# A change to a kernel

A Trainium2 kernel in raw Bass. Each change is traced through the code before it is run; then its result is given, and at the end why.

## The inputs

The reference program's inputs, by name, type and shape:

~~~text
x: float32 [16, 256, 512]
ctx_1024: float32 [16, 256, 256]
fside_BxSx2_0: float32 [16, 256, 2]
g_xattn: float32 [1]
g_ffn: float32 [1]
L0_xattn_Wq: float32 [512, 512]
L0_xattn_Wkv: float32 [256, 1024]
L0_xattn_Wout: float32 [512, 512]
L0_xattn_bout: float32 [512]
L0_ffn_gate_w: float32 [512, 8]
L0_ffn_up_w: float32 [512, 2048]
L0_ffn_down_w: float32 [2048, 512]
L0_ffn_expert_weight: float32 [512, 512]
L0_ffn_ln_gamma: float32 [512]
L0_ffn_ln_beta: float32 [512]
~~~

## The kernel

This version passes the check below. Parts that the changes do not touch are left out, as marked.

~~~python
from contextlib import ExitStack
import numpy as np
import concourse.bass as bass
from concourse import mybir
from concourse.alu_op_type import AluOpType as ALU
F32 = mybir.dt.float32
F32R = mybir.dt.float32r
ACT = mybir.ActivationFunctionType
AX = mybir.AxisListType
P = 128
B, S, D = 16, 256, 512
CD = 256
NH, HD = 32, 16
# ... lines 14 to 16 left out
POS = 2
HALF = HD // POS // 2
ANG = POS * HALF
TT = S // P
KC = D // P
CC = CD // P
NT = B * TT
STEPS = NH // 2
GROUPS = NH // 4
SCALE = 1.0 / float(np.sqrt(HD))
MC = INTER // P
BLK = 512
NB = B * S // BLK
UT = BLK // P
INC = 16
Q_PARTS = (0, 1, 0)
K_PARTS = (0, 0, 1)
ROWS_A = 3 * HD
# ... lines 35 to 55 stand in the diff
    return not isinstance(b, int) or 0 <= b < B
def flamingo_gated(nc, x, ctxT, posT, g_x, g_f, wq, wkv, wout, bout, gate, up, down, wexp, gamma, beta, out):
    xt_d = x.rearrange("b (t p) d -> (b t) p d", p=P)
    out_d = out.rearrange("b (t p) d -> (b t) p d", p=P)
    ctx_d = ctxT.rearrange("b (c p) s -> b p c s", p=P)
    qk_d = [[[nc.dram_tensor(f"{x}T_{'hl'[part]}_{par}", [D, S], F32, kind="Internal").ap() for part in range(2)]
             for x in "qk"] for par in range(2)]
    x1_d = nc.dram_tensor("x1_scratch", [NT, P, D], F32, kind="Internal").ap()
    with ExitStack() as stack:
# ... lines 65 to 71 left out
        pP = bank("pP", [P, 512])
        pM = bank("pM", [P, 512])
        pT = bank("pT", [P, 512])
        acc = [pA[:, 0, :], pA[:, 1, :], pB[:, 0, :], pB[:, 1, :]]
        pU = [pO[:, :], pP[:, :]]
        pE = pM[:, :]
        pX = pT[:, :]
# ... lines 79 to 89 left out
        def sb1(name, shape, dt=F32):
            return first.enter_context(nc.sbuf_tensor(name, shape, dt))
        wq_s = [sb1(f"wq{i}", [P, KC, D], F32R) for i in range(2)]
        wk_s = [sb1(f"wk{i}", [P, CC, D], F32R) for i in range(2)]
        wv_s = [sb1(f"wv{i}", [P, CC, D], F32R) for i in range(2)]
        wo_s = [sb1(f"wo{i}", [P, KC, D], F32R) for i in range(2)]
        st_q = [sb1(f"stq{i}", [P, STEPS, S], F32R) for i in range(2)]
        st_k = [sb1(f"stk{i}", [P, STEPS, S], F32R) for i in range(2)]
        qT = [sb1(f"qT{i}", [P, KC, S], F32R) for i in range(2)]
        kT = [sb1(f"kT{i}", [P, KC, S], F32R) for i in range(2)]
        probs = sb1("probs", [P, 4, 2, TT, S])
        v_s = [sb1(f"v{i}", [P, TT, NH, HD + 1]) for i in range(2)]
        ctx_raw = sb1("ctx_raw", [P, CC, S])
        ctx_s = [[sb1(f"ctx{i}{j}", [P, CC, S], F32R) for j in range(2)] for i in range(2)]
        xin = [sb1(f"xin{i}", [P, D]) for i in range(2)]
        xn = sb1("xn", [P, D])
        xnT = [sb1(f"xnT{i}", [P, KC, P], F32R) for i in range(2)]
        rot = {"Q": sb1("rot_q", [P, D]), "K": sb1("rot_k", [P, D])}
        rot2 = sb1("rot2", [P, D])
# ... lines 109 to 115 stand in the diff
        gbout = sb1("gbout", [P, D])
        mneg = [sb1(f"mneg{i}", [P, TT, NH]) for i in range(2)]
# ... lines 118 to 127 stand in the diff
            return second.enter_context(nc.sbuf_tensor(name, shape, dt))
        up_s = [sb2(f"up{i}", [P, KC, INTER], F32R) for i in range(2)]
        dn_s = [sb2(f"dn{i}", [P, MC, D], F32R) for i in range(2)]
        ex_s = [sb2(f"ex{i}", [P, KC, D], F32R) for i in range(2)]
        gt_s = [sb2(f"gt{i}", [P, KC, NEXP], F32R) for i in range(2)]
        gt_raw = sb2("gt_raw", [P, KC, NEXP])
        fT = [[sb2(f"fT{i}{j}", [P, KC, BLK], F32R) for j in range(2)] for i in range(2)]
        relu = [sb2(f"relu{i}", [P, BLK]) for i in range(2)]
        hid = [[sb2(f"hid{i}{j}", [P, BLK], F32R) for j in range(2)] for i in range(2)]
        fx = sb2("fx", [P, D])
        fres = sb2("fres", [P, D])
        y_s = sb2("y_s", [P, UT, D])
        g_gamma = sb2("g_gamma", [P, D])
        g_beta = sb2("g_beta", [P, D])
# ... lines 142 to 161 left out
        ctx_in = sem("ctx_in")
        ctx_split = sem("ctx_split")
# ... lines 164 to 168 left out
        p_done = sem("p_done")
# ... lines 170 to 176 left out
        m_done = sem("m_done")
# ... lines 178 to 183 left out
        av_taken = sem("av_taken")
        t_done = sem("t_done")
# ... lines 186 to 190 left out
        x1_made = sem("x1_made")
        x1_out = [sem(f"x1_out{t}") for t in range(2)]
# ... lines 193 to 218 left out
        for c in range(KC):
            chunks.append((wq[c * P:(c + 1) * P, :], wq_s, c))
        for c in range(CC):
            chunks.append((wkv[c * P:(c + 1) * P, 0:D], wk_s, c))
        for c in range(CC):
            chunks.append((wkv[c * P:(c + 1) * P, D:2 * D], wv_s, c))
        for c in range(KC):
            chunks.append((wout[c * P:(c + 1) * P, :], wo_s, c))
# ... lines 227 to 229 left out
        for m in range(MC):
            ffn_chunks += [("up", m), ("dn", m)]
            if m >= 7 and m < 7 + KC:
                ffn_chunks.append(("ex", m - 7))
        chunk_no = {key: W1 + k for k, key in enumerate(ffn_chunks)}
# ... lines 235 to 237 left out
        def ffn_chunk(key):
            kind, m = key
            if kind == "up":
                return up_d[:, :, m * P:(m + 1) * P], [w[:, :, m * P:(m + 1) * P] for w in up_s]
            if kind == "dn":
                return down[m * P:(m + 1) * P, :], [w[:, m, :] for w in dn_s]
            return wexp[m * P:(m + 1) * P, :], [w[:, m, :] for w in ex_s]
        def raw2(k, key):
            r = y_s[:, k % 4, :]
            return r.rearrange("p (c n) -> p c n", c=KC) if key[0] == "up" else r
# ... lines 248 to 262 stand in the diff
            sp.dma_start(g_ffn[:], g_f.partition_broadcast(P)).then_inc(small_in, INC)
            sp.dma_start(gbout[:], bout.partition_broadcast(P)).then_inc(small_in, INC)
            sp.dma_start(pos_s, posT).then_inc(small_in, INC)
            for k, (src, _, _) in enumerate(chunks):
# ... lines 267 to 273 stand in the diff
                        sp.wait_ge(xn_made, n - 1)
                    alone(sp)
                    sp.dma_start(xin[t][:], xt_d[n]).then_inc(x_in[t], INC)
                if some(b):
                    sp.wait_ge(ctx_split, 2 * b)
                alone(sp)
                sp.dma_start(ctx_raw[:], ctx_d[b]).then_inc(ctx_in, INC)
            def store_turned(b, par):
                sp.wait_ge(p_taken, len(PREP_JOBS) * (b + 1))
                alone(sp)
                if some(b - 1):
                    for half in range(2):
                        sp.wait_ge(st_in[half], INC * STACK_DMAS * (b - 1))
                        alone(sp)
                for dst, src in zip(qk_d[par], (qT, kT)):
                    for part in range(2):
                        sp.dma_start(dst[part].rearrange("(c p) s -> p c s", p=P),
                                     src[part][:].bitcast(F32)).then_inc(turned_out, INC)
            def load_stacks(b, par, half):
                sp.wait_ge(turned_out, 4 * INC * (b + 1))
                alone(sp)
                if some((b - 2) * STEPS + 8 * (half + 1)):
                    sp.wait_ge(b_done, (b - 2) * STEPS + 8 * (half + 1))
                for dst, src, parts in ((st_q[par], qk_d[par][0], Q_PARTS), (st_k[par], qk_d[par][1], K_PARTS)):
                    for r, part in enumerate(parts):
                        heads = src[part].rearrange("(l q d) s -> q d l s", q=2, d=HD)
                        for q in range(2):
                            row = 64 * q + HD * r
                            sp.dma_start(dst[row:row + HD, 8 * half:8 * half + 8, :].bitcast(F32),
                                         heads[q, :, 8 * half:8 * half + 8, :]).then_inc(st_in[half], INC)
            def load_max(b, par, half):
                sp.wait_ge(m_taken, len(MID_JOBS) * b + MID_JOBS.index(f"m{half}") + 1)
                for part in range(2):
                    for q in range(2):
                        row = 64 * q + ROWS_A + part
                        sp.dma_start(st_q[par][row:row + 1, 8 * half:8 * half + 8, :].bitcast(F32),
# ... lines 310 to 319 stand in the diff
                        if some(bt):
# ... lines 321 to 342 stand in the diff
            sp.dma_start(g_beta[:], beta.partition_broadcast(P)).then_inc(f_small, INC)
            sp.dma_start(gt_raw[:], gate.rearrange("(c p) e -> p c e", p=P)).then_inc(f_small, INC)
            def load_fx(n):
                if some(n):
                    sp.wait_ge(x_done, x_job(n - 1) + 1)
                alone(sp)
                sp.dma_start(fx[:], x1_d[n]).then_inc(fx_in, INC)
# ... lines 350 to 359 left out
            def next_fx(j, u):
                sp.wait_ge(x_done, (UT + 2) * (j + 1) + u if u else (UT + 2) * j + UT)
                alone(sp)
                sp.dma_start(fx[:], x1_d[(j + 1) * UT + u]).then_inc(fx_in, INC)
            def fblock(j, first_block=False, last=False):
                if not first_block:
                    for u in range(UT):
                        n = (j - 1) * UT + u
                        sp.dma_start(fres[:], x1_d[n]).then_inc(fres_in, INC)
                        sp.wait_ge(out_made, n + 1)
                        alone(sp)
                        sp.dma_start(out_d[n], y_s[:, u, :]).then_inc(out_out[u], INC)
                if first_block:
                    for m in range(MC):
                        if m + 2 in X_AT:
                            next_fx(j, X_AT.index(m + 2))
# ... lines 376 to 381 left out
            with sp.Fori(0, (NB - 2) // 2) as trip:
                fblock(2 * trip + 1)
                fblock(2 * trip + 2)
# ... lines 385 to 389 left out
        def _(pool):
            nc.gpsimd.memset(ident[:], 0.0).then_inc(ident_made, 1)
            nc.gpsimd.memset(neg_half[:], -0.5)
            for i in range(2):
                last = nc.gpsimd.memset(v_s[i][:, :, :, HD:HD + 1], 1.0)
# ... lines 395 to 398 left out
            def inv_std(count):
                pool.wait_ge(mv_made, count)
                if some(count - 1):
                    pool.wait_ge(rstd_made, count - 1)
                alone(pool)
                nc.gpsimd.tensor_scalar_add(var_eps[:], meanvar[:, 1:2], EPS).then_inc(ve_made, 1)
                pool.wait_ge(ve_made, count)
                nc.gpsimd.tensor_tensor(rstd[:], var_eps[:], neg_half[:], ALU.pow).then_inc(rstd_made, 1)
            def rope_sum(b, name):
                r = ROPES.index(name)
# ... lines 409 to 426 stand in the diff
                    for t in range(TT):
# ... lines 428 to 437 stand in the diff
                n = j * UT + u
                ffn_inv_std(count)
                y = y_s[:, u, :]
                pool.wait_ge(z_made, n + 1)
# ... lines 442 to 458 left out
            with pool.Fori(0, (NB - 2) // 2) as trip:
                fblock(2 * trip + 1)
                fblock(2 * trip + 2)
# ... lines 462 to 465 left out
        def _(act):
            act.wait_ge(setup, 8)
            nc.scalar.activation(sin_a, ang.rearrange("p n a j -> p n (a j)"), ACT.Sin).then_inc(trig, 1)
            nc.scalar.activation(cos_a, turns.rearrange("p n a j -> p n (a j)"), ACT.Sin).then_inc(trig, 1)
# ... lines 470 to 472 left out
            for k, (_, dst, c) in enumerate(chunks):
                act.wait_ge(w_raw[k % 4], INC * (k // 4 + 1))
                nc.scalar.copy(dst[0][:, c, :], raw1[k % 4]).then_inc(w_hi, 1)
            def job(kind, name, i, par):
                if kind == "p":
                    b, par = i + 2, par % 2
                    if not within(b) or name not in PREP_SPLITS:
                        return
                    act.wait_ge(p_done, len(PREP_JOBS) * b + PREP_JOBS.index(name) + 1)
                    psum = pP[:, :].rearrange("p (c s) -> p c s", c=KC)
                    t = int(name[-1])
                    if name[0] == "X":
                        nc.scalar.copy(xnT[0][:], psum).then_inc(p_hi, 1)
                        return
                    if some(b):
                        act.wait_ge(turned_out, 4 * INC * b)
                    if name[0] == "q":
                        nc.scalar.mul(qT[0][:, :, t * P:(t + 1) * P], psum, SCALE).then_inc(p_hi, 1)
                    else:
                        nc.scalar.copy(kT[0][:, :, t * P:(t + 1) * P], psum).then_inc(p_hi, 1)
                elif kind in "mn":
                    b = i + 1 if kind == "m" else i
                    par = (par + 1) % 2 if kind == "m" else par % 2
                    if not within(b):
                        return
                    act.wait_ge(m_done, len(MID_JOBS) * b + MID_JOBS.index(name) + 1)
                    k = int(name[-1])
                    if name[0] == "V":
                        if some(b - 1):
                            act.wait_ge(av_done, GROUPS * (b - 1))
                        nc.scalar.copy(v_s[par][:, k, :, 0:HD],
                                       pM[:, :].rearrange("p (h e) -> p h e", h=NH)).then_inc(m_taken, 1)
                    else:
                        if some(2 * b + k):
# ... lines 507 to 527 stand in the diff
                        act.wait_ge(b_done, STEPS * i + s + 1)
                        if some(GROUPS * i + s // 2 - 1):
                            act.wait_ge(av_done, GROUPS * i + s // 2 - 1)
# ... lines 531 to 540 stand in the diff
            nc.scalar.copy(gt_s[0][:], gt_raw[:]).then_inc(gt_hi, 1)
            def split(key):
                k = chunk_no[key]
                act.wait_ge(w_raw[k % 4], INC * (k // 4 + 1))
                nc.scalar.copy(ffn_chunk(key)[1][0], raw2(k, key)).then_inc(w_hi, 1)
            def turned(j, par, u):
                act.wait_ge(x_done, (UT + 2) * j + u + 1)
                nc.scalar.copy(fT[par][0][:, :, u * P:(u + 1) * P],
                               pX.rearrange("p (c s) -> p c s", c=KC)).then_inc(x_hi, 1)
            def fblock(j, par, first_block=False, last=False):
                for m in range(MC):
                    a = MC * j + m
                    act.wait_ge(u_done, a + 1)
                    if some(a - 1):
# ... lines 555 to 557 left out
                    if some(a - 1):
# ... lines 559 to 563 left out
                    if not last and m in X_AT:
                        turned(j + 1, (par + 1) % 2, X_AT.index(m))
                    if m in E_AT:
                        u = E_AT.index(m)
# ... lines 568 to 571 left out
            def expert_out(j, par, u):
                act.wait_ge(e_done, UT * j + u + 1)
                act.wait_ge(route_made, j + 1)
                if isinstance(j, int) and j == 0:
# ... lines 576 to 585 left out
            with act.Fori(0, (NB - 2) // 2) as trip:
                fblock(2 * trip + 1, 1)
                fblock(2 * trip + 2, 0)
            fblock(NB - 1, 1, last=True)
        @block.tensor
        def _(pe):
            pe.wait_ge(ident_made, 2)
# ... lines 593 to 624 stand in the diff
                                       lambda w, c: wk_s[w][:, c, :], CC)
                    else:
# ... lines 627 to 633 stand in the diff
                    if not within(b):
                        return
                    pos = MID_JOBS.index(name)
                    k = int(name[-1])
                    if some(len(MID_JOBS) * b + pos):
                        pe.wait_ge(m_taken, len(MID_JOBS) * b + pos)
                    if name[0] == "V":
                        last = product(pM[:, :], lambda a, c: ctx_s[par][a][:, c, k * P:(k + 1) * P],
                                       lambda w, c: wv_s[w][:, c, :], CC)
                    else:
                        pe.wait_ge(max_done, STEPS * b + 8 * (k + 1))
                        for t in range(TT):
                            last = nc.tensor.transpose(pM[0:NH // 2, t * P:(t + 1) * P],
# ... lines 647 to 667 stand in the diff
                if some(STEPS * b + s):
                    pe.wait_ge(max_done, STEPS * b + s)
                for t in range(TT):
                    for q in range(2):
                        rows = slice(64 * q, 64 * q + ROWS_A)
# ... lines 673 to 675 left out
            def logits_b(b, par, s):
                if s % 8 == 0:
                    pe.wait_ge(m_in, 4 * INC * (2 * b + s // 8 + 1))
                if some(STEPS * b + s):
                    pe.wait_ge(exp_done, STEPS * b + s)
                for t in range(TT):
# ... lines 682 to 686 left out
            def times_v(b, par, g):
                pe.wait_ge(exp_done, STEPS * b + 2 * g + 2)
                if g == 0:
                    pe.wait_ge(m_taken, len(MID_JOBS) * b + V_DONE)
                if some(GROUPS * b + g):
                    pe.wait_ge(av_taken, GROUPS * b + g)
                for t in range(TT):
                    for j in range(4):
                        last = nc.tensor.matmul(pO[32 * j:32 * j + HD + 1, 0:S], v_s[par][:, t, 4 * g + j, :],
                                                probs[:, (2 * g + j // 2) % 4, j % 2, t, :],
                                                start=(t == 0), stop=(t == TT - 1))
                last.then_inc(av_done, 1)
            def iteration(i, par):
                for s in range(STEPS):
                    if within(i + 1):
                        logits_a(i + 1, (par + 1) % 2, s)
                    for item in SLOTS.get((s, 0), []):
                        job(item[0], item[2:], i, par)
                    if within(i):
                        if s >= 2 and s % 2 == 0:
                            times_v(i, par % 2, s // 2 - 1)
                        logits_b(i, par % 2, s)
                    for item in SLOTS.get((s, 1), []):
# ... lines 710 to 716 stand in the diff
                if some((UT + 2) * j + u):
                    pe.wait_ge(x_taken, (UT + 2) * j + u)
                turn(pX, lambda c: fx[:, c * P:(c + 1) * P]).then_inc(x_done, 1)
            def routing(j, par):
                pe.wait_ge(x_taken, (UT + 2) * j + UT)
                product(pX[0:NEXP, :], lambda a, c: gt_s[a][:, c, :], lambda w, c: fT[par][w][:, c, :],
                        KC).then_inc(x_done, 1)
            def routing_turned(j):
                pe.wait_ge(x_taken, (UT + 2) * j + UT + 1)
                alone(pe)
# ... lines 727 to 730 left out
            def hidden(j, par, m, first_block):
                a = MC * j + m
                if some(a - 1):
# ... lines 734 to 738 left out
                product(pU[m % 2], lambda x_, c: up_s[x_][:, c, m * P:(m + 1) * P],
                        lambda w, c: fT[par][w][:, c, :], KC).then_inc(u_done, 1)
            def shared(j, m, first_block):
                a = MC * j + m
                pe.wait_ge(hid_lo, a + 1)
                if m == 0 and some(UT * j):
# ... lines 745 to 747 left out
                for u in range(UT):
                    for k, (x_, w) in enumerate(PASSES):
# ... lines 750 to 752 left out
            def expert(j, par, u, first_block):
                if first_block:
                    pe.wait_ge(w_lo, chunk_no["ex", KC - 1] + 1)
                if some(UT * j + u):
                    pe.wait_ge(e_taken, UT * j + u)
                product(pE, lambda a, c: fT[par][a][:, c, u * P:(u + 1) * P], lambda w, c: ex_s[w][:, c, :],
                        KC).then_inc(e_done, 1)
            def fblock(j, par, first_block=False, last=False):
                for m in range(MC):
# ... lines 762 to 768 left out
                    if not last and m in X_AT:
                        turned(j + 1, X_AT.index(m))
                    if m in E_AT:
                        expert(j, par, E_AT.index(m), first_block)
# ... lines 773 to 777 left out
            with pe.Fori(0, (NB - 2) // 2) as trip:
                fblock(2 * trip + 1, 1)
                fblock(2 * trip + 2, 0)
            fblock(NB - 1, 1, last=True)
        @block.vector
        def _(dve):
# ... lines 784 to 789 left out
            for j in range(HALF):
                freq = float(np.float32(ROPE_BASE ** (-j / HALF)))
                last = nc.vector.tensor_scalar(ang[:, :, :, j], pos_s, freq, None, ALU.mult)
# ... lines 793 to 797 left out
            nc.vector.tensor_scalar(turns, ang, 1.0 / two_pi, round_to, ALU.mult, ALU.add).then_inc(setup, 1)
            dve.wait_ge(setup, 2)
            nc.vector.tensor_scalar(turns, turns, -round_to, None, ALU.add).then_inc(setup, 1)
            for k, part in enumerate((hi_pi, two_pi - hi_pi)):
                dve.wait_ge(setup, 3 + k)
                nc.vector.scalar_tensor_tensor(ang, turns, -part, ang, ALU.mult, ALU.add).then_inc(setup, 1)
            dve.wait_ge(setup, 5)
            pi = float(np.float32(3.1415925))
            nc.vector.tensor_scalar(ang, ang, pi, -pi, ALU.min, ALU.max).then_inc(setup, 1)
            dve.wait_ge(setup, 6)
            nc.vector.scalar_tensor_tensor(turns, ang, -1.0, ang, ALU.mult, ALU.min).then_inc(setup, 1)
            dve.wait_ge(setup, 7)
            nc.vector.tensor_scalar(turns, turns, float(np.pi) / 2, None, ALU.add).then_inc(setup, 1)
            dve.wait_ge(trig, 2)
            nc.vector.tensor_copy(cos_t[:, :, :, 0], cos_a)
            nc.vector.tensor_copy(cos_t[:, :, :, 1], cos_a)
            nc.vector.tensor_copy(sin_t[:, :, :, 1], sin_a)
            nc.vector.tensor_scalar(sin_t[:, :, :, 0], sin_a, -1.0, None, ALU.mult).then_inc(tables, 1)
            dve.wait_ge(gates_made, 2)
            nc.vector.tensor_scalar(gbout[:], gbout[:], g_att[:, 0:1], None, ALU.mult).then_inc(bias_made, 1)
            for k, (_, dst, c) in enumerate(chunks):
                dve.wait_ge(w_hi, k + 1)
                nc.vector.tensor_tensor(dst[1][:, c, :], raw1[k % 4], dst[0][:, c, :].bitcast(F32),
                                        ALU.subtract).then_inc(w_lo, 1)
            dve.wait_ge(tables, 1)
            def mean_var(src, count):
                if some(count - 1):
# ... lines 825 to 827 left out
                if some(count - 1):
                    dve.wait_ge(rstd_made, count - 1)
                alone(dve)
                nc.vector.bn_aggr(meanvar[:], stats[:]).then_inc(mv_made, 1)
            def normalise(dst, src, count):
                dve.wait_ge(rstd_made, count)
                return nc.vector.tensor_scalar(dst, src, meanvar[:, 0:1], rstd[:, 0:1], ALU.subtract, ALU.mult)
            def job(kind, name, i, par):
                if kind == "p":
                    b = i + 2
                    if not within(b):
                        return
                    pos = PREP_JOBS.index(name)
                    t = int(name[-1])
                    if name in PREP_SPLITS:
                        dve.wait_ge(p_hi, len(PREP_SPLITS) * b + PREP_SPLITS.index(name) + 1)
                        psum = pP[:, :].rearrange("p (c s) -> p c s", c=KC)
                        if name[0] == "X":
                            op = nc.vector.tensor_tensor(xnT[1][:], psum, xnT[0][:].bitcast(F32), ALU.subtract)
                        else:
                            src, scale = (qT, SCALE) if name[0] == "q" else (kT, 1.0)
                            cut = slice(t * P, (t + 1) * P)
                            op = nc.vector.scalar_tensor_tensor(src[1][:, :, cut], psum, scale,
                                                                src[0][:, :, cut].bitcast(F32),
                                                                ALU.mult, ALU.subtract)
                        op.then_inc(p_taken, 1)
                        return
                    dve.wait_ge(p_done, len(PREP_JOBS) * b + pos + 1)
                    n = TT * b + t
                    xv = pP[:, :].rearrange("p (h k two) -> p h k two", h=NH, two=2)
                    r = ROPES.index(name)
                    def table(a):
                        return a[:, bass.ds(n, 1), :, :].to_broadcast([P, NH, ANG, 2])
# ... lines 861 to 863 left out
                    if some(len(ROPES) * b + r):
                        dve.wait_ge(roped, len(ROPES) * b + r)
                    nc.vector.tensor_tensor(view(rot2), xv[:, :, :, ::-1], table(sin_t), ALU.mult).then_inc(p_taken, 1)
                elif kind in "mn":
                    b = i + 1 if kind == "m" else i
                    if not within(b) or name[0] == "V":
                        return
                    dve.wait_ge(m_hi, 2 * b + int(name[-1]) + 1)
# ... lines 872 to 878 stand in the diff
                    t = int(name[-1]) if name[0] != "a" or name[1] == "T" else int(name[1])
                    if name[:2] == "aT":
                        dve.wait_ge(t_hi, TT * b + t + 1)
                        nc.vector.tensor_tensor(aT[1][:], pT[:, :].rearrange("p (c s) -> p c s", c=KC),
                                                aT[0][:].bitcast(F32), ALU.subtract).then_inc(t_taken, 1)
                        return
                    dve.wait_ge(t_done, len(TAIL_JOBS) * b + pos + 1)
                    if name[0] == "O":
                        n = TT * b + t
                        dve.wait_ge(res_made, n + 1)
                        nc.vector.scalar_tensor_tensor(xres[t][:], pT[:, :], g_att[:, 0:1], xres[t][:],
                                                       ALU.mult, ALU.add).then_inc(x1_made, 1)
                        dve.wait_ge(x1_made, n + 1)
                        nc.vector.nop().then_inc(t_taken, 1)
# ... lines 893 to 916 stand in the diff
                        b = i + 1
                        dve.wait_ge(a_done, STEPS * b + s + 1)
                        nc.vector.tensor_reduce(
# ... lines 920 to 929 stand in the diff
            nc.vector.tensor_scalar(g_gamma[:], g_gamma[:], g_ffn[:, 0:1], None, ALU.mult).then_inc(gb_made, 1)
            nc.vector.tensor_scalar(g_beta[:], g_beta[:], g_ffn[:, 0:1], None, ALU.mult).then_inc(gb_made, 1)
            dve.wait_ge(gt_hi, 1)
            nc.vector.tensor_tensor(gt_s[1][:], gt_raw[:], gt_s[0][:].bitcast(F32), ALU.subtract).then_inc(gt_lo, 1)
            def split(key):
                k = chunk_no[key]
                dve.wait_ge(w_hi, k + 1)
                hi, lo = ffn_chunk(key)[1]
                nc.vector.tensor_tensor(lo, raw2(k, key), hi.bitcast(F32), ALU.subtract).then_inc(w_lo, 1)
            def norm_in(n, count):
                dve.wait_ge(fx_in, INC * (n + 1))
                mean_var(fx[:], NT + count)
                normalise(fx[:], fx[:], NT + count).then_inc(fxn_made, 1)
            def turned(j, par, u):
                dve.wait_ge(x_hi, UT * j + u + 1)
                cut = slice(u * P, (u + 1) * P)
                nc.vector.tensor_tensor(fT[par][1][:, :, cut], pX.rearrange("p (c s) -> p c s", c=KC),
                                        fT[par][0][:, :, cut].bitcast(F32), ALU.subtract).then_inc(x_taken, 1)
# ... lines 948 to 953 left out
            def norm_y(j, u, count):
                n = UT * j + u
                dve.wait_ge(y_made, n + 1)
                mean_var(y_s[:, u, :], NT + count)
                normalise(y_s[:, u, :], y_s[:, u, :], NT + count).then_inc(z_made, 1)
            def fblock(j, par, first_block=False, last=False):
# ... lines 960 to 962 left out
                for m in range(MC):
# ... lines 964 to 968 left out
                    nc.vector.tensor_tensor(hid[m % 2][1][:], r[:], hid[m % 2][0][:].bitcast(F32),
                                            ALU.subtract).then_inc(hid_lo, 1)
                    if m == 3:
# ... lines 972 to 975 left out
                        alone(dve)
# ... lines 977 to 984 left out
                    if not last and m + 1 in X_AT:
                        u = X_AT.index(m + 1)
                        norm_in(UT * (j + 1) + u, done + UT + u + 1)
                    if not last and m in X_AT:
                        turned(j + 1, (par + 1) % 2, X_AT.index(m))
# ... lines 990 to 998 left out
            with dve.Fori(0, (NB - 2) // 2) as trip:
                fblock(2 * trip + 1, 1)
                fblock(2 * trip + 2, 0)
# ... lines 1002 to 1007 left out
def kernel(**inputs):
    import concourse.bacc as bacc
    from concourse.bass_utils import run_bass_kernel_spmd
    a = {k: np.asarray(v) for k, v in inputs.items()}
    pos = a["fside_BxSx2_0"].reshape(NT, P, POS)
    arrays = {
        "x": a["x"],
        "ctxT": a["ctx_1024"].transpose(0, 2, 1),
        "posT": pos.transpose(1, 0, 2),
# ... lines 1017 to 1029 left out
    arrays = {k: np.ascontiguousarray(v) for k, v in arrays.items()}
    nc = bacc.Bacc("TRN2", target_bir_lowering=False, num_devices=1)
    args = [nc.dram_tensor(k, v.shape, mybir.dt.from_np(v.dtype), kind="ExternalInput").ap()
            for k, v in arrays.items()]
    out = nc.dram_tensor("out", (B, S, D), F32, kind="ExternalOutput").ap()
# ... lines 1035 to 1037 left out
~~~

## The check

Each version is built for the chip and then run in the instruction-level simulator with its race detector on. The run must end, and the outputs must be finite and agree with the reference within bounds. A version can fail by a data race, a semaphore race, a deadlock, NaN or inf, wrong values, a read of memory that it has not written, or a refusal by the build. The simulator fills memory that was never written with NaN and refuses most reads of bytes that still belong to an earlier tile. The race detector takes semaphore waits and drains, with what follows from them, as order. Queue order serves between TensorE's matmuls and transposes, except in the row-tile case below; on another engine it does not order a compute instruction's write after an earlier compute instruction's read, whatever the distance. It also counts as data races, when nothing orders them, two engines on one PSUM bank and 32-partition quadrant, reads included; two matmuls from different row tiles of one tiling mode into one bank and quadrant; and two Pool instructions in which different Q7 cores both read or both write the same 16 partitions, the cores being counted from each operand's start partition. A wait on an engine's compute instruction covers its earlier compute instructions. Most reads of SBUF or PSUM bytes last written under another tensor's name are refused, padding included.

## Change 1, to the kernel above

~~~diff
--- before.py
+++ after.py
@@ -35,21 +35,29 @@
 ROWS_B = ROWS_A + 2
 STACK_DMAS = 2 * len(Q_PARTS) * 2
 PASSES = ((0, 0), (1, 0), (0, 1))
-PREP_JOBS = ("X0", "Q0", "K0", "X1", "qT0", "Q1", "kT0", "K1", "qT1", "kT1")
-PREP_SPLITS = ("X0", "X1", "qT0", "kT0", "qT1", "kT1")
-ROPES = ("Q0", "K0", "Q1", "K1")
+PREP_JOBS = ("K0", "X0", "Q0", "kT0", "qT0", "X1", "Q1", "K1", "qT1", "kT1")
+PREP_SPLITS = tuple(job for job in PREP_JOBS if job[0] == "X" or job[1] == "T")
+ROPES = tuple(job for job in PREP_JOBS if job[0] in "QK")
 MID_JOBS = ("m0", "V0", "V1", "m1")
 V_DONE = MID_JOBS.index("V1") + 1
-TAIL_JOBS = ("a00", "a01", "aT0", "a10", "O0", "a11", "aT1", "O1")
+POOL_ORDER = (0, "K0", "Q0", 1, "Q1", "K1")
+TAIL_JOBS = ("a00", "a10", "a01", "a11", "aT0", "O0", "aT1", "O1")
+LN_AT = (0, 5)
+LATE = (0, 0, 0, 0, 0, 0, 0, 0, 0, 0, 0, 0, 0, 0, 0, 0)
 SLOTS = {
-    (0, 0): ["t:a00"], (0, 1): ["t:a01"], (1, 0): ["t:aT0"], (1, 1): ["t:a10", "n:m1"],
-    (2, 0): ["p:X0"], (3, 0): ["t:O0"], (3, 1): ["p:Q0"], (4, 0): ["t:a11"], (4, 1): ["p:K0"],
-    (5, 0): ["t:aT1"], (5, 1): ["p:X1"], (6, 0): ["p:qT0"], (6, 1): ["t:O1"], (7, 1): ["p:Q1"],
-    (8, 0): ["p:kT0"], (9, 0): ["p:K1"], (9, 1): ["m:m0"], (10, 0): ["m:V0"], (10, 1): ["p:qT1"],
-    (11, 0): ["p:kT1"], (12, 0): ["m:V1"],
+    (0, 1): ["p:K0"], (1, 0): ["t:a01"], (1, 1): ["p:X0"], (2, 0): ["t:a11"], (2, 1): ["p:Q0<"],
+    (3, 0): ["n:m1"], (3, 1): ["p:Q0"], (4, 0): ["t:aT0"], (4, 1): ["p:kT0"], (5, 0): ["p:qT0"],
+    (5, 1): ["t:O0<"], (6, 0): ["p:X1"], (6, 1): ["t:O0"], (7, 1): ["p:Q1<"], (8, 0): ["t:aT1"],
+    (8, 1): ["p:Q1"], (9, 0): ["m:m0"], (9, 1): ["p:K1"], (10, 0): ["p:qT1"], (10, 1): ["t:O1<"],
+    (11, 0): ["p:kT1"], (11, 1): ["t:O1"], (12, 1): ["m:V0"], (13, 0): ["h:a00"], (13, 1): ["m:V1"],
+    (14, 0): ["h:a10"],
 }
-for kind, jobs in (("p", PREP_JOBS), ("t", TAIL_JOBS), ("m", MID_JOBS[:-1]), ("n", MID_JOBS[-1:])):
-    assert [x[2:] for at in sorted(SLOTS) for x in SLOTS[at] if x[0] == kind] == list(jobs), kind
+def jobs_of(kinds):
+    return [(x[0], x[2:]) for at in sorted(SLOTS) for x in SLOTS[at] if x[0] in kinds and x[-1] != "<"]
+assert [x for _, x in jobs_of("p")] == list(PREP_JOBS)
+assert jobs_of("th") == [("t", x) for x in TAIL_JOBS[2:]] + [("h", x) for x in TAIL_JOBS[:2]]
+assert jobs_of("mn") == [("n", MID_JOBS[-1])] + [("m", x) for x in MID_JOBS[:-1]]
+CUT = [x[2:-1] for items in SLOTS.values() for x in items if x[-1] == "<"]
 def some(count):
     return not isinstance(count, int) or count > 0
 def within(b):
@@ -109,7 +117,7 @@
         cos_t = sb1("cos_t", [P, NT, ANG, 2])
         sin_t = sb1("sin_t", [P, NT, ANG, 2])
         av_s = sb1("av_s", [P, GROUPS, S])
-        attn = sb1("attn", [P, D])
+        attn = [sb1(f"attn{t}", [P, D]) for t in range(TT)]
         rden = sb1("rden", [P, NH // 2])
         aT = [sb1(f"aT{i}", [P, KC, P], F32R) for i in range(2)]
         xres = [sb1(f"xres{i}", [P, D]) for i in range(2)]
@@ -118,10 +126,10 @@
         mT = [sb1(f"mT{i}", [NH // 2, S], F32R) for i in range(2)]
         raw1 = [probs[:, k, :, :, :].rearrange("p a b s -> p (a b s)")[:, 0:D] for k in range(4)]
         pos_s = av_s[:, 0, 0:NT * POS].rearrange("p (n a) -> p n a", a=POS)
-        ang = av_s[:, 1, :].rearrange("p (n a j) -> p n a j", a=POS, j=HALF)
-        turns = av_s[:, 2, :].rearrange("p (n a j) -> p n a j", a=POS, j=HALF)
-        sin_a = av_s[:, 3, :].rearrange("p (n k) -> p n k", k=ANG)
-        cos_a = av_s[:, 4, :].rearrange("p (n k) -> p n k", k=ANG)
+        ang = av_s[:, 1, 0:NT * ANG].rearrange("p (n a j) -> p n a j", a=POS, j=HALF)
+        turns = av_s[:, 2, 0:NT * ANG].rearrange("p (n a j) -> p n a j", a=POS, j=HALF)
+        sin_a = av_s[:, 3, 0:NT * ANG].rearrange("p (n k) -> p n k", k=ANG)
+        cos_a = av_s[:, 4, 0:NT * ANG].rearrange("p (n k) -> p n k", k=ANG)
         first.close()
         second = ExitStack()
         def sb2(name, shape, dt=F32):
@@ -248,15 +256,14 @@
         def alone(eng):
             eng.sem_inc(passed, 1)
         block = stack.enter_context(nc.Block())
-        def phase1(eng, iteration, prologue):
-            for i in prologue:
+        def phase1(eng, iteration, ahead=0):
+            for i in range(-2, 2):
                 iteration(i, i)
-            with eng.Fori(0, (B - 4) // 2) as trip:
+            with eng.Fori(0, (B - 4) // 2 - ahead) as trip:
                 iteration(2 * trip + 2, 0)
                 iteration(2 * trip + 3, 1)
-            for i in range(B - 2, B + 1):
+            for i in range(B - 2 - 2 * ahead, B + 1):
                 iteration(i, i)
-        PRO = (-2, -1, 0, 1)
         @block.sync
         def _(sp):
             sp.dma_start(g_att[:], g_x.partition_broadcast(P)).then_inc(small_in, INC)
@@ -267,7 +274,7 @@
                 if k >= 4:
                     sp.wait_ge(w_lo, k - 3)
                 sp.dma_start(raw1[k % 4], src).then_inc(w_raw[k % 4], INC)
-            def load_x(b, par):
+            def load_x(b):
                 for t in range(TT):
                     n = b * TT + t
                     if some(n - 1):
@@ -310,10 +317,15 @@
                                      mT[part][q:NH // 2:2, :].bitcast(F32)).then_inc(m_in, INC)
             def iteration(i, par):
                 b2, b1, bt = i + 2, i + 1, i - 1
+                def store_x1(t):
+                    n = bt * TT + t
+                    sp.wait_ge(x1_made, n + 1)
+                    alone(sp)
+                    sp.dma_start(x1_d[n], xres[t][:]).then_inc(x1_out[t], INC)
                 if within(b1):
                     load_stacks(b1, (par + 1) % 2, 1)
-                if within(b2) and not (isinstance(i, int) and i == -2):
-                    load_x(b2, par % 2)
+                if within(i):
+                    load_max(i, par % 2, 1)
                 if within(bt):
                     for t in range(TT):
                         n = bt * TT + t
@@ -321,22 +333,19 @@
                             sp.wait_ge(x1_out[t], INC * bt)
                         alone(sp)
                         sp.dma_start(xres[t][:], xt_d[n]).then_inc(res_in[t], INC)
-                if within(i):
-                    load_max(i, par % 2, 1)
-                if within(bt):
-                    for t in range(TT):
-                        n = bt * TT + t
-                        sp.wait_ge(x1_made, n + 1)
-                        alone(sp)
-                        sp.dma_start(x1_d[n], xres[t][:]).then_inc(x1_out[t], INC)
+                    store_x1(0)
                 if within(b1):
                     load_max(b1, (par + 1) % 2, 0)
+                if within(i + 3):
+                    load_x(i + 3)
                 if within(b2):
                     store_turned(b2, par % 2)
                     load_stacks(b2, par % 2, 0)
-            load_x(0, 0)
+                if within(bt):
+                    store_x1(1)
+            load_x(0)
             sp.wait_ge(k_ones, 1)
-            phase1(sp, iteration, PRO)
+            phase1(sp, iteration, ahead=1)
             for t in range(TT):
                 sp.wait_ge(x1_out[t], INC * B)
             sp.dma_start(g_gamma[:], gamma.partition_broadcast(P)).then_inc(f_small, INC)
@@ -409,18 +418,20 @@
                 pool.wait_ge(p_taken, len(PREP_JOBS) * b + PREP_JOBS.index(name) + 1)
                 t1 = rot[name[0]]
                 nc.gpsimd.tensor_tensor(t1[:], t1[:], rot2[:], ALU.add).then_inc(roped, 1)
+            def split_ctx(b, par):
+                pool.wait_ge(ctx_in, INC * (b + 1))
+                hi, lo = ctx_s[par]
+                if some(b - 1):
+                    pool.wait_ge(m_done, len(MID_JOBS) * (b - 2) + V_DONE)
+                alone(pool)
+                nc.gpsimd.tensor_copy(hi[:], ctx_raw[:]).then_inc(ctx_split, 1)
+                pool.wait_ge(ctx_split, 2 * b + 1)
+                nc.gpsimd.tensor_tensor(lo[:], ctx_raw[:], hi[:].bitcast(F32), ALU.subtract).then_inc(ctx_split, 1)
             def iteration(i, par):
                 b2, bt = i + 2, i - 1
                 if within(b2):
-                    inv_std(b2 * TT + 1)
-                    pool.wait_ge(ctx_in, INC * (b2 + 1))
-                    hi, lo = ctx_s[par % 2]
-                    if some(b2 - 1):
-                        pool.wait_ge(m_done, len(MID_JOBS) * (b2 - 2) + V_DONE)
-                    alone(pool)
-                    nc.gpsimd.tensor_copy(hi[:], ctx_raw[:]).then_inc(ctx_split, 1)
-                    pool.wait_ge(ctx_split, 2 * b2 + 1)
-                    nc.gpsimd.tensor_tensor(lo[:], ctx_raw[:], hi[:].bitcast(F32), ALU.subtract).then_inc(ctx_split, 1)
+                    for what in POOL_ORDER[:3]:
+                        inv_std(b2 * TT + what + 1) if isinstance(what, int) else rope_sum(b2, what)
                 if within(bt):
                     if isinstance(i, int) and bt == 0:
                         pool.wait_ge(bias_made, 1)
@@ -428,10 +439,12 @@
                         pool.wait_ge(res_in[t], INC * (bt + 1))
                         nc.gpsimd.tensor_tensor(xres[t][:], xres[t][:], gbout[:], ALU.add).then_inc(res_made, 1)
                 if within(b2):
-                    inv_std(b2 * TT + 2)
-                    for name in ROPES:
-                        rope_sum(b2, name)
-            phase1(pool, iteration, PRO)
+                    for what in POOL_ORDER[3:]:
+                        inv_std(b2 * TT + what + 1) if isinstance(what, int) else rope_sum(b2, what)
+                if within(i + 3):
+                    split_ctx(i + 3, (par + 1) % 2)
+            split_ctx(0, 0)
+            phase1(pool, iteration, ahead=1)
             def ffn_inv_std(count):
                 inv_std(NT + count)
             def finish_y(j, u, count):
@@ -507,21 +520,22 @@
                             act.wait_ge(m_in, 4 * INC * (2 * b + k))
                         nc.scalar.copy(mT[0][:], pM[0:NH // 2, 0:S]).then_inc(m_hi, 1)
                 else:
-                    b = i - 1
+                    b = i - 1 if kind == "t" else i
                     if not within(b) or name[:2] != "aT":
                         return
                     act.wait_ge(t_done, len(TAIL_JOBS) * b + TAIL_JOBS.index(name) + 1)
                     nc.scalar.copy(aT[0][:], pT[:, :].rearrange("p (c s) -> p c s", c=KC)).then_inc(t_hi, 1)
             def take_av(b, g):
                 act.wait_ge(av_done, GROUPS * b + g + 1)
-                need = len(TAIL_JOBS) * (b - 1) + (4 if g < GROUPS // 2 else 6)
+                need = len(TAIL_JOBS) * (b - 1) + (2 if g < GROUPS // 2 else 4)
                 if some(need):
                     act.wait_ge(t_done, need)
                 nc.scalar.copy(av_s[:, g, :], pO[:, 0:S]).then_inc(av_taken, 1)
             def iteration(i, par):
                 for s in range(STEPS):
                     for item in SLOTS.get((s, 0), []):
-                        job(item[0], item[2:], i, par)
+                        if item[-1] != "<":
+                            job(item[0], item[2:], i, par)
                     if within(i):
                         if s >= 2 and s % 2 == 0:
                             take_av(i, s // 2 - 1)
@@ -531,10 +545,11 @@
                         nc.scalar.activation(probs[:, s % 4, :, :, :].rearrange("p a b s -> p a (b s)"),
                                              pB[:, :, :], ACT.Exp).then_inc(exp_done, 1)
                     for item in SLOTS.get((s, 1), []):
-                        job(item[0], item[2:], i, par)
+                        if item[-1] != "<":
+                            job(item[0], item[2:], i, par)
                 if within(i):
                     take_av(i, GROUPS - 1)
-            phase1(act, iteration, PRO)
+            phase1(act, iteration)
             for t in range(TT):
                 act.wait_ge(x1_out[t], INC * B)
             act.wait_ge(f_small, 3 * INC)
@@ -593,32 +608,34 @@
             pe.wait_ge(o_zeroed, 1)
             pe.wait_ge(consts_made, 1)
             pe.wait_ge(w_lo, W1)
-            def product(dst, lhs, rhs, chunks_):
-                n = 0
-                for c in range(chunks_):
+            def product(dst, lhs, rhs, chunks_, half=None):
+                low = chunks_ // 2 if half == 1 else 0
+                high = chunks_ // 2 if half == 0 else chunks_
+                for c in range(low, high):
                     for a, w in PASSES:
-                        last = nc.tensor.matmul(dst, lhs(a, c), rhs(w, c), start=(n == 0),
-                                                stop=(n == 3 * chunks_ - 1))
-                        n += 1
+                        last = nc.tensor.matmul(dst, lhs(a, c), rhs(w, c), start=(c == 0 and (a, w) == PASSES[0]),
+                                                stop=(c == chunks_ - 1 and (a, w) == PASSES[-1]))
                 return last
             def turn(dst, src):
                 for c in range(KC):
                     last = nc.tensor.transpose(dst[:, c * P:(c + 1) * P], src(c), ident[:])
                 return last
             def job(kind, name, i, par):
+                name, half = (name[:-1], 0) if name[-1] == "<" else (name, 1 if name in CUT else None)
                 if kind == "p":
                     b, par = i + 2, par % 2
                     if not within(b):
                         return
                     pos = PREP_JOBS.index(name)
-                    if some(len(PREP_JOBS) * b + pos):
+                    if half != 1 and some(len(PREP_JOBS) * b + pos):
                         pe.wait_ge(p_taken, len(PREP_JOBS) * b + pos)
                     t = int(name[-1])
                     if name[0] == "X":
                         pe.wait_ge(xn_made, TT * b + t + 1)
                         last = turn(pP, lambda c: xn[:, c * P:(c + 1) * P])
                     elif name[0] == "Q":
-                        last = product(pP[:, :], lambda a, c: xnT[a][:, c, :], lambda w, c: wq_s[w][:, c, :], KC)
+                        last = product(pP[:, :], lambda a, c: xnT[a][:, c, :], lambda w, c: wq_s[w][:, c, :], KC,
+                                       half)
                     elif name[0] == "K":
                         pe.wait_ge(ctx_split, 2 * b + 2)
                         last = product(pP[:, :], lambda a, c: ctx_s[par][a][:, c, t * P:(t + 1) * P],
@@ -627,7 +644,8 @@
                         src = rot[name[0].upper()]
                         pe.wait_ge(roped, len(ROPES) * b + ROPES.index(name[0].upper() + name[-1]) + 1)
                         last = turn(pP, lambda c: src[:, c * P:(c + 1) * P])
-                    last.then_inc(p_done, 1)
+                    if half != 0:
+                        last.then_inc(p_done, 1)
                 elif kind in "mn":
                     b = i + 1 if kind == "m" else i
                     par = (par + 1) % 2 if kind == "m" else par % 2
@@ -647,21 +665,23 @@
                                                        mneg[par][:, t, k * 16:(k + 1) * 16], ident[:])
                     last.then_inc(m_done, 1)
                 else:
-                    b = i - 1
+                    b = i - 1 if kind == "t" else i
                     if not within(b):
                         return
                     pos = TAIL_JOBS.index(name)
-                    if some(len(TAIL_JOBS) * b + pos):
+                    if half != 1 and some(len(TAIL_JOBS) * b + pos):
                         pe.wait_ge(t_taken, len(TAIL_JOBS) * b + pos)
                     if name[:2] == "aT":
-                        last = turn(pT, lambda c: attn[:, c * P:(c + 1) * P])
+                        last = turn(pT, lambda c: attn[int(name[-1])][:, c * P:(c + 1) * P])
                     elif name[0] == "O":
-                        last = product(pT[:, :], lambda a, c: aT[a][:, c, :], lambda w, c: wo_s[w][:, c, :], KC)
+                        last = product(pT[:, :], lambda a, c: aT[a][:, c, :], lambda w, c: wo_s[w][:, c, :], KC,
+                                       half)
                     else:
-                        t, half = int(name[1]), int(name[2])
-                        pe.wait_ge(av_taken, GROUPS * b + GROUPS // 2 * (half + 1))
-                        last = turn(pT, lambda c: av_s[:, GROUPS // 2 * half + c, t * P:(t + 1) * P])
-                    last.then_inc(t_done, 1)
+                        t, heads = int(name[1]), int(name[2])
+                        pe.wait_ge(av_taken, GROUPS * b + GROUPS // 2 * (heads + 1))
+                        last = turn(pT, lambda c: av_s[:, GROUPS // 2 * heads + c, t * P:(t + 1) * P])
+                    if half != 0:
+                        last.then_inc(t_done, 1)
             def logits_a(b, par, s):
                 if s % 8 == 0:
                     pe.wait_ge(st_in[s // 8], INC * STACK_DMAS * (b + 1))
@@ -710,7 +730,7 @@
                         job(item[0], item[2:], i, par)
                 if within(i):
                     times_v(i, par % 2, GROUPS - 1)
-            phase1(pe, iteration, PRO)
+            phase1(pe, iteration)
             def turned(j, u):
                 n = UT * j + u
                 pe.wait_ge(fxn_made, n + 1)
@@ -872,7 +892,7 @@
                     nc.vector.tensor_tensor(mT[1][:], pM[0:NH // 2, 0:S], mT[0][:].bitcast(F32),
                                             ALU.subtract).then_inc(m_taken, 1)
                 else:
-                    b = i - 1
+                    b = i - 1 if kind == "t" else i
                     if not within(b):
                         return
                     pos = TAIL_JOBS.index(name)
@@ -893,24 +913,24 @@
                         return
                     half = int(name[2])
                     heads = pT[:, :].rearrange("p (h e) -> p h e", e=32)
-                    c = 4 * b + 2 * t + half
+                    c = 4 * b + pos
                     nc.vector.reciprocal(rden[:], heads[:, :, HD]).then_inc(rd_made, 1)
                     dve.wait_ge(rd_made, c + 1)
                     nc.vector.tensor_tensor(
-                        attn[:, half * D // 2:(half + 1) * D // 2].rearrange("p (h e) -> p h e", e=HD),
+                        attn[t][:, half * D // 2:(half + 1) * D // 2].rearrange("p (h e) -> p h e", e=HD),
                         heads[:, :, 0:HD], rden[:].unsqueeze(2).to_broadcast([P, NH // 2, HD]),
                         ALU.mult).then_inc(t_taken, 1)
             def iteration(i, par):
                 for s in range(STEPS):
                     if within(i + 2):
-                        for t, at in ((0, 0), (1, 3)):
+                        for t, at in enumerate(LN_AT):
                             n = TT * (i + 2) + t
                             if s == at:
                                 dve.wait_ge(x_in[t], INC * (i + 3))
                                 mean_var(xin[t][:], n + 1)
                             if s == at + 1:
                                 if some(n):
-                                    before = len(PREP_JOBS) * (i + 2) + 1 if t else len(PREP_JOBS) * (i + 1) + 4
+                                    before = len(PREP_JOBS) * (i + 1 + t) + PREP_JOBS.index(f"X{1 - t}") + 1
                                     dve.wait_ge(p_done, before)
                                 normalise(xn[:], xin[t][:], n + 1).then_inc(xn_made, 1)
                     if within(i + 1):
@@ -920,10 +940,13 @@
                             mneg[(par + 1) % 2][:, :, 2 * s:2 * s + 2].rearrange("p t q -> p q t"),
                             pA[:, :, :].rearrange("p q (t k) -> p q t k", t=TT), AX.X, ALU.max,
                             negate=True).then_inc(max_done, 1)
-                    for slot in range(2):
-                        for item in SLOTS.get((s, slot), []):
-                            job(item[0], item[2:], i, par)
-            phase1(dve, iteration, PRO)
+                    due = [(s - 1, 1)] if s and LATE[s - 1] else []
+                    due += [(s, 0)] + ([] if LATE[s] and s < STEPS - 1 else [(s, 1)])
+                    for at in due:
+                        for item in SLOTS.get(at, []):
+                            if item[-1] != "<":
+                                job(item[0], item[2:], i, par)
+            phase1(dve, iteration)
             for t in range(TT):
                 dve.wait_ge(x1_out[t], INC * B)
             dve.wait_ge(f_small, 3 * INC)
~~~

### Trace

1. Hunks in order.
- Tables: PREP_JOBS, TAIL_JOBS and SLOTS are reordered; POOL_ORDER, LN_AT and LATE are new. "<" marks the first half of a cut product; kind "h" is a tail job run in the same iteration.
- SBUF: `attn` becomes two tiles, +2 KiB per partition. `ang`, `turns`, `sin_a`, `cos_a` get explicit column ranges.
- `phase1`: an `ahead` argument moves the last loop trip of SP and Pool into straight code.
- SP: `load_x(i+3)`, the order of loads and stores, `store_x1` split.
- Pool: `split_ctx` moves to i+3; POOL_ORDER drives rstd and rope.
- ACT: "<" is skipped, kind "h", `need` becomes 2/4.
- PE: halves of products in pP and pT.
- DVE: kind "h", `attn[t]`, `c = 4*b+pos`, LN waits, `due`.

2. Asserts. SLOTS in order gives p: K0, X0, Q0, kT0, qT0, X1, Q1, K1, qT1, kT1, equal to PREP_JOBS. The t jobs are a01, a11, aT0, O0, aT1, O1, which is TAIL_JOBS[2:]; h gives a00, a10. The mn list is m1, m0, V0, V1. In PREP_SPLITS, `job[1] == "T"` picks kT0, qT0, qT1, kT1, plus the X jobs. ROPES is K0, Q0, Q1, K1. CUT is Q0, O0, Q1, O1. NT*ANG = 32*16 = 512 against an av_s row of S = 256: ANG = POS*HALF with HALF = 32//2//2, and NH, HD = 32, 16. HALF depends on HD in the line `HALF = HD // POS // 2` = 16//2//2 = 4, so ANG = 8 and NT*ANG = 256. The slice is the full row and changes nothing.

3. Does a cut product in pP or pT get overwritten between its halves? Q0< is (2,1) and Q0 is (3,1); between them sits n:m1, which uses pM. Q1< (7,1), then t:aT1 in pT, then Q1. O0< (5,1), p:X1 in pP, O0 (6,1). O1< (10,1), p:kT1, O1. No foreign write enters the bank. For KC = 4 the first half covers c = 0,1 with start on c = 0, the second c = 2,3 with stop at c = 3. Only half 0 carries the taken wait and only half 1 the increment, so the counts stay one per job.

4. Does Q0 wait on its inputs? Its half 0 waits p_taken >= 10b+2, which covers X0's `xnT[1]` subtract; that followed p_hi from ACT. Q1 waits 10b+6, after X1 at position 5. ACT's rewrite of xnT[0] by X1 waits p_done 10b+6, a PE increment after Q0.

5. xn reuse on DVE. For t = 0, n = 2b: before = 10(b-1) + index("X1") + 1 = 10(b-1)+6. For t = 1: 10b + index("X0") + 1 = 10b+2. These name the previous reader of xn. LN_AT (0,5): normalise t = 1 runs at s = 6 before slot (6,0), and PE X1 is at (6,0). Normalise t = 0 is at s = 1, before X0 at (1,1). K0 at (0,1) on PE precedes X0 and DVE's K0 job comes at s = 0 after mean_var: no cycle.

6. Pool's order: rstd for t = 0, then rope K0, Q0, then the xres adds, then rstd t = 1, Q1, K1. rstd 0 needs mv_made at DVE s = 0, before the K0 job at s = 0. K0 needs p_taken 10b+1; K0's normalise is not required. Q0's p_taken arrives at DVE s = 3. Then xres adds wait res_in; SP issues those after load_max(i,1), which needs m1 taken at (3,0). DVE's mean_var for t = 1 is at s = 5, and its bn_aggr waits on earlier rstd. The normalise at s = 6 needs rstd 1, hence res_in, hence x1_out[t] of the previous bt. O0 is at (6,1) and waits res_made. kT0 at (4,1) on PE waits roped 4b+1, qT0 at (5,0) roped 4b+2; Pool gives both before the xres adds.

7. SP order: load_stacks(b1, half 1), load_max(i,1), xres loads (t = 1 needs x1_out[1], whose store was last in the prior iteration), store_x1(0) needing O0 at (6,1), load_max(b1,0) needing m0 at (9,0), load_x(i+3), store_turned needing kT1 at (11,0), load_stacks half 0, store_x1(1) needing O1 at (11,1). logits_b at s = 8 needs m_in for half 1, given by m1 at (3,0). logits_b at s = 0 of the next iteration needs load_max(b1,0), done. load_stacks(b2, half 0) waits b_done (i)*16+8, inside this iteration. logits_a(i+1) at s = 0 of the next iteration needs st_in[0], issued before store_x1(1): no cycle.

8. load_x(i+3) waits xn_made >= n-1 for both tiles; with b = i+3, t = 1: n-1 = 2(i+3), so xn_made covers tiles 0..2(i+3)-1, the second tile of batch i+2, normalised at s = 6. ctx_raw waits ctx_split 2b, made by Pool's split_ctx(i+2) of the previous iteration. Prologue: load_x(0), then i = -2 loads 1. Pool runs split_ctx(0,0), then iteration -2 ends with split_ctx(1). The i+3 range ends at i = 12; `within` is static only for integers, so the loop must stop with i <= 12. With ahead=1 the trips number 5, i = 2..11, then 12..16. ACT, PE, DVE keep 6 trips, 2..13, where i+2 <= 15 holds.

9. split_ctx(i+3) overwrites ctx_s[(i+3)%2]. It waits m_done 4(b-2)+3 with b = i+3, that is V1 of batch i+1, in slot (13,1) of iteration i. Does it cover K reads of batch i+1? K1 of i+1 ran in iteration i-1 on PE, earlier. Parity: iteration calls with (par+1)%2, batch i+3 has parity i+1, agreeing. The next batch's K0 at (0,1) waits ctx_split 2b+2, while Pool needs V1 at (13,1) one iteration earlier: no cycle.

10. h jobs: a00 at (13,0) for batch i waits av_taken 8i+4. GROUPS = 8, so groups 0–3; times_v group 3 runs at s = 8 and its ACT copy at s = 8. ACT's take_av(i,7) and PE times_v(i,7) come after. a10 at (14,0) likewise. a01 at (1,0) of the next iteration needs av_taken 8i+8, met by the end of iteration i. pT order: O1 of batch i-1 at (11,1) precedes a00, whose wait t_taken 8i+0 covers O1's nop. `need`: batch b groups 0–3 overwrite columns read by a00, a10 of b-1, t_done 8(b-1)+2; groups 4–7 wait 8(b-1)+4, after a01, a11. Matches.

11. attn and rden on DVE. Positions a00 0, a10 1, a01 2, a11 3; c = 4b+pos matches rd_made's count, one reciprocal per job. rden's next write by reciprocal follows the earlier tensor_tensor read: its t_taken is waited by PE before the next transpose, and DVE waits that t_done, so it is ordered. attn[0] rewritten by a00 of b+1: aT0 of b read it, t_done earlier. aT0 at pos 4 waits t_taken 8b+4.

12. aT: aT0 at (4,0), O0 reads until (6,1); aT1 at (8,0): ACT waits t_done 8b+7, after O0's increment. O0 half 0 waits t_taken 8b+5. xres[0] stored after x1_made; the Pool add waits res_in. x1_made count n+1 in order O0, O1. Closed.

13. qT/kT rewrite: kT0 now comes first in position 3. ACT waits turned_out 64b for batch b, all four stores of batches before b. DVE's low half waits p_hi behind that. rot["K"] rewritten by K1 at (9,1) after K0's rope; kT0 reads rot K at (4,1). K1's DVE job follows p_done of kT0, position 3, so it is ordered. K0 of the next batch waits p_done past kT1. Q likewise: Q1 at position 6 after qT0 at 4. rot2 waits `roped` 4b+r; for Q0, r = 1, K0 summed. But Q1, r = 2, needs Q0 summed; K1, r = 3, needs Q1 summed; all in Pool's order.

14. Pool waits p_taken by index: K0 1, Q0 3, Q1 7, K1 8. rstd for t = 1 comes before Q1. inv_std counts remain alternating 1, 2. `var_eps` and meanvar: bn_aggr waits rstd_made count-1; the meanvar overwrite by t = 1 follows the normalise of t = 0 on DVE. That read is waited through DVE's later Q0 job wait on PE work that needs xn_made. For the next batch's t = 0, the t = 1 normalise precedes X1, waited by p_hi: ordered.

15. PSUM and space: pP and pT keep one PE writer and readers behind p_done or t_done. ACT and DVE reads of a split job are ordered by p_hi and t_hi. The memory sum cannot be formed as some allocations are left out; attn grows by 2048 bytes in the first phase. The DVE `due` list with LATE all zero gives slots (s,0),(s,1), s = 15 included, as before.

16. Forecast: every moved wait traced has a matching increment and no cycle was met. The riskiest new access is the early split into ctx_s, closed by `pool.wait_ge(m_done, len(MID_JOBS) * (b - 2) + V_DONE)`. The remaining doubt is the unseen space total and left-out wait lines. The expected outcome is a pass.

Verdict before the run: it passes the check (chance of passing: 77 in 100).

### Result

The version passed the check.

## Why change 1 passed

A near version deadlocked:

~~~text
DeadlockException: Deadlock detected!
simulate(): machine quiescent with 12 timeline(s) still parked — deadlock:
  Core 0: PE waits for DVE, DVE waits for PE.
  The program has branches, so an instruction said to be still to come may never run.
  Core 0: PE is stuck at I-3925 (EventSemaphore, just before kernel.py:621): t_taken (Sem144) is 0 and must be >= 1. DVE I-8551 (TensorTensor, kernel.py:919) would add 1, but comes 1 instruction after I-8549, where DVE is stuck; 47 more instructions would add to it.
[cut]
~~~

From that version to this one:

~~~diff
--- before.py
+++ after.py
@@ -678,7 +678,7 @@
                                        half)
                     else:
-                        t, half = int(name[1]), int(name[2])
-                        pe.wait_ge(av_taken, GROUPS * b + GROUPS // 2 * (half + 1))
-                        last = turn(pT, lambda c: av_s[:, GROUPS // 2 * half + c, t * P:(t + 1) * P])
+                        t, heads = int(name[1]), int(name[2])
+                        pe.wait_ge(av_taken, GROUPS * b + GROUPS // 2 * (heads + 1))
+                        last = turn(pT, lambda c: av_s[:, GROUPS // 2 * heads + c, t * P:(t + 1) * P])
                     if half != 0:
                         last.then_inc(t_done, 1)
~~~

The easiest place to break was the variable `half` in PE's `job`. At the top it marks the part of a cut product: 0 for a `<` item, 1 for the rest of it, None for an uncut job. At the end, `if half != 0:` decides whether `last.then_inc(t_done, 1)` runs. The tail transposes also need a head-group index, and this version holds it under its own name: `t, heads = int(name[1]), int(name[2])`. For a00 and a10 `half` therefore stays None and t_done rises.

The near version wrote `t, half = int(name[1]), int(name[2])`. For a00 that sets `half` to 0, so the transpose is issued without its increment. DVE's a00 waits for t_done of 8*0 + 0 + 1 = 1, likely the point where it is stuck at I-8549. PE goes on to a10, whose wait is t_taken >= 8*0 + 1 = 1. The message shows that wait at value 0, with DVE's TensorTensor I-8551, likely the multiply into `attn[t]`, as the next to add to it. Each engine waits for the other. The rule comes from the code: a name that guards an increment must not be reassigned before the guard.

On a chip. No chip run of this version is shown, and a pass in the simulator leaves that open.

The trace in hindsight. The forecast was right. No step took up the place that decides between the two versions. Step 3 came nearest: its account of the wait and the increment holds for cut products, but it did not ask what `half` is for an uncut tail transpose. Steps 10 to 12 used t_done and t_taken counts that assume a00 and a10 increment; the line with `heads` makes that true, and no step quotes it.

False: step 2, "NT*ANG = 32*16 = 512"; ANG is 2*4 = 8, so the product is 32*8 = 256, as that step later says. Step 15 left the space total open because allocations are left out, and step 16 kept left-out wait lines as a doubt; the run settles both for the check.

To carry over. When a change adds a part marker that guards a semaphore increment at the end of a shared job function, check every branch between its assignment and the guard for a reuse of that name, and evaluate the guard for the jobs that are not split.
